# A change to a kernel

A Trainium2 kernel in raw Bass. Each change is traced through the code before it is run; then its result is given, and at the end why.

## The inputs

From the reference program:

~~~python
kernel_name = 'mk_adj_seq_d2_adj_r2_1f9991'
~~~

The reference program's inputs, by name, type and shape:

~~~text
x: float32 [16, 512, 256]
adj: int32 [16, 512, 512]
L0_gnn_Wq: float32 [2, 128, 256]
L0_gnn_bq: float32 [2, 128]
L0_gnn_Wk: float32 [2, 128, 256]
L0_gnn_bk: float32 [2, 128]
L0_gnn_Wc: float32 [2, 256, 256]
L0_gnn_ln_g: float32 [2, 256]
L0_gnn_ln_b: float32 [2, 256]
L1_gnn_Wq: float32 [256, 256]
L1_gnn_bq: float32 [256]
L1_gnn_Wk: float32 [256, 256]
L1_gnn_bk: float32 [256]
L1_gnn_Wv: float32 [256, 256]
L1_gnn_bv: float32 [256]
L1_gnn_Wo: float32 [256, 256]
L1_gnn_bo: float32 [256]
L1_gnn_gamma: float32 [256]
L1_gnn_beta: float32 [256]
~~~

## The kernel

This version passes the check below. Parts that the changes do not touch are left out, as marked.

~~~python
from contextlib import ExitStack
import concourse.bass as bass
from concourse import mybir
P = 128
NB, N, D = 16, 512, 256
F = 128
H, HD = 8, 32
NT = N // P
DC = D // P
LN_EPS = 1e-5
L0_SCALE = float(F) ** -0.5 / 256
L1_SCALE = float(HD) ** -0.5 / 256
MASKED = -1e33
UP = 16.0
NONE_LEFT = 1e28
SUM_FLOOR = 0.5
LOOP_SLOTS = [("H", 3, "i"), ("H", 4, "i"), ("H", 5, "i"), ("L", 0, "i+2"), ("H", 6, "i"), ("H", 7, "i"),
              ("H", 0, "i+1"), ("H", 1, "i+1"), ("H", 2, "i+1"), ("L", 1, "i+2")]
LOOPS = NB - 2
LOOP_TILES = len(LOOP_SLOTS) * NT
TAIL_SLOTS = [("H", h, "i") for h in range(3, 8)] + [("H", h, "i+1") for h in range(8)]
AHEAD = 4
PT_RING = 5
MASKS = 3
SBANKS = 3
LOOP_JOBS = [
# ... lines 27 to 46 left out
PRO_BLOCKS = [
    (3, [("L", 0, 0), ("L", 0, 1)],
     [("X", (0, 1), 0, 0), ("S", None, 0, 0), ("QK", (2, 0), 0, 0), ("XW", (1, 2), 0, 0)],
     [("D", None, 0, 0, (1,)),
      ("QK", (0, 1), 1, 0, (0, 0)),
      ("M", None, 1, 0, (0,)),
      ("N", None, 0, 0, (4,)),
      ("AV", (2, 0), 0, 0, (2, 2, 3, 3)),
      ("X", (1, 0), 0, 1, (7, 7)),
      ("AV", (2, 1), 1, 0, (6, 7, 7, 7)),
      ("XW", (1, 2), 1, 0, (3, 4)),
      ("B", (0, 1), 0, 0, (5,)),
      ("W", None, 0, 1, (2, 5)),
      ("W", None, 0, 2, (5, 6)),
      ("M", None, 1, 1, (0,)),
      ("N", None, 1, 0, (7,))]),
    (3, [("L", 1, 0)],
     [("QK", (0, 2), 0, 1), ("XW", (0, 1), 0, 1)],
     [("Z", (2,), 0, 0, (1,)),
      ("AV", (0, 1), 0, 1, (2, 3, 3, 3)),
      ("N", None, 0, 1, (3,))]),
    (3, [("L", 1, 1)],
     [("QK", (2, 0), 1, 1), ("XW", (1, 2), 1, 1), ("X", (0, 1), 0, 2)],
     [("QH", (2, 0), 0, 0, (0, 0)),
      ("QH", (1, 2), 0, 1, (1, 1)),
      ("C", (0,), 0, 0, (2,))]),
    (4, [("H", 0, 0), ("H", 1, 0), ("H", 2, 0)],
     [],
     [("V", (0, 2), 0, 0, (1, 3)),
      ("M", None, 2, 0, (3,)),
      ("M", None, 2, 1, (5,)),
      ("AV", (1, 2), 1, 1, (6, 8, None, None))]),
]
TAIL_JOBS = [
    ("AV", (1, 2), "i+1", 1, (None, None, 0, 0)),
    ("R", None, "i", 0, (3,)),
    ("N", None, "i+1", 1, (1,)),
    ("OG", (2, 0), "i", 0, (3, 4, 6)),
# ... lines 85 to 91 left out
    ("OG", (2, 0), "i+1", 0, (35, 37, 40)),
    ("R", None, "i+1", 1, (51,)),
    ("OG", (1, 2), "i+1", 1, (51, 51, 51)),
    ("WO", (0, 1), "i+1", 0, (51, 51)),
]
PRO_TILES = NT * sum(len(slots) for _, slots, _, _ in PRO_BLOCKS)
PARTS = {"AV": 4, "OG": 3, "R": 1, "N": 1, "S": 1, "B": 1, "Z": 1, "C": 1, "D": 1, "M": 1}
PRO_SLOTS = sum(len(slots) for _, slots, _, _ in PRO_BLOCKS)
LOOP_COPIES = [(), (3,), (3,), (), (3,), (), (1, 3), (3,), (), ()]
PRO_COPIES, TAIL_COPIES = [(3,)] * (PRO_SLOTS - 3) + [(1, 3)] * 3, [(3,)] * 5 + [(1, 3)] * 8
DVE_COPIES = PRO_COPIES + LOOP_COPIES * LOOPS + TAIL_COPIES
def graph_attention(nc, x, adj, l0, l1, out):
    fp32, fp16, bf16, i32 = mybir.dt.float32, mybir.dt.float16, mybir.dt.bfloat16, mybir.dt.int32
    ALU, ACT = mybir.AluOpType, mybir.ActivationFunctionType
# ... lines 106 to 109 left out
    with ctx:
        def sb(name, shape, dt=fp32):
            return ctx.enter_context(nc.sbuf_tensor(name, shape, dt))
        def sem(name):
            return ctx.enter_context(nc.semaphore(name))
# ... lines 115 to 119 left out
        wv1 = sb("wv1", [P, 2, DC, D], fp16)
# ... lines 121 to 131 left out
        bv1 = sb("bv1", [P, D])
        bv_wide = sb("bv_wide", [P, DC, P])
        gain = sb("gain", [P, 3, D])
        shift = sb("shift", [P, 3, D])
        ident = sb("ident", [P, P])
# ... lines 137 to 139 left out
        x2 = sb("x2", [P, NT, D])
# ... lines 141 to 149 left out
        y_l = sb("y_l", [P, NT, D])
# ... lines 151 to 154 left out
        pt_h = sb("pt_h", [P, PT_RING, NT, N])
# ... lines 156 to 173 left out
        rstd = {s: sb(f"rstd_{s}", [P, NT]) for s in "LF"}
        shift_wide = rb[:].rearrange("p (l c n) -> p l c n", l=2, c=DC)
        bo1 = ot[:, 1, 0:D]
        adj_next = stack[:].rearrange("p h a n -> p (h a n)").bitcast(i32)[:, 0:NT * N] \
            .rearrange("p (t n) -> p t n", t=NT)
        raw_flat = pt_h[:].rearrange("p h t n -> p (h t n)")
        raw, at = {}, 0
        for name, width in (("wq0", 2 * DC * F), ("wk0", 2 * DC * F), ("wc0", 2 * DC * D),
                            ("wq1", DC * D), ("wk1", DC * D), ("wv1", DC * D)):
            raw[name] = raw_flat[:, at:at + width]
            at += width
        ps_s = [ctx.enter_context(nc.psum_tensor(f"ps_s{n}", [P, N], fp32)) for n in range(SBANKS)]
        ps_t = [ctx.enter_context(nc.psum_tensor(f"ps_t{n}", [P, NT, P], fp32)) for n in range(2)]
        ps_j = [ctx.enter_context(nc.psum_tensor(f"ps_j{n}", [P, N], fp32)) for n in range(3)]
        bounce = nc.dram_tensor("bounce", [DC, 4, HD, 4, N], fp16).ap()
# ... lines 189 to 196 left out
        transposed, copied_act, copied_dve = sem("transposed"), sem("copied_act"), sem("copied_dve")
# ... lines 198 to 203 left out
        weights0_in, weights1_in, wide_ready = sem("weights0_in"), sem("weights1_in"), sem("wide_ready")
        biases0_in, biases_in, bias0_ready = sem("biases0_in"), sem("biases_in"), sem("bias0_ready")
        bias_sums, bias_ready = sem("bias_sums"), sem("bias_ready")
        bias_added = sem("bias_added")
        head_sums, head_added, head_bias_ready = sem("head_sums"), sem("head_added"), sem("head_bias_ready")
        bv_ready, bv_through, shift_ready = sem("bv_ready"), sem("bv_through"), sem("shift_ready")
        scaled, weights_hi, weights_ready = sem("scaled"), sem("weights_hi"), sem("weights_ready")
        hi_ready = {j: sem(f"{j}_hi_ready") for j in "QK"}
        lo_ready = {j: sem(f"{j}_lo_ready") for j in "QK"}
        bounced = [[sem(f"{j}_bounced{c}") for c in range(DC)] for j in "QK"]
        stacked = [sem(f"stacked{c}") for c in range(DC)]
        some_ready, r_l_ready = sem("some_ready"), sem("r_l_ready")
        r_h_ready, r_wide_ready = sem("r_h_ready"), sem("r_wide_ready")
# ... lines 217 to 230 left out
        FIRST = 2
# ... lines 232 to 234 left out
        N_BIASES_IN = 3
        N_WEIGHTS_IN = 2 + 2 * 3
        def slots_before(i):
            return sum(len(slots) for _, slots, _, _ in PRO_BLOCKS) + len(LOOP_SLOTS) * i
        def nth(b, l):
            if isinstance(b, int) and b + l == 1:
                return 2 if l else 1
            return 2 * b + l
        def l_buffer(b, l):
            return 1 if isinstance(b, int) and (b, l) == (1, 0) else l
        def q_and_k(b, l):
            if isinstance(b, int) and (b, l) == (1, 0):
                return xt2[:, 0], xt2[:, 1]
            return qt0[:], kt0[:]
        def by_dve(q, r):
            return r in DVE_COPIES[q]
        def copied(q, r):
            mine = [t for t in range(NT) if by_dve(q, t) == by_dve(q, r)]
            by_dve_before = sum(map(len, DVE_COPIES[:q]))
            before = by_dve_before if by_dve(q, r) else NT * q - by_dve_before
            return copied_dve if by_dve(q, r) else copied_act, before + mine.index(r) + 1
        def pt_of(b, n):
            return pt_h[:, (H * b + n) % PT_RING]
        def scores_bank(pos):
            return pos % SBANKS if pos < LOOP_TILES - 1 else 1
        def scores_since(pos):
            return next(d for d in range(1, LOOP_TILES) if scores_bank((pos - d) % LOOP_TILES) == scores_bank(pos))
        def dma_turn(b, l):
            return (None, 1)[b] + l if b < 2 else nth(b, l) - 1
        def wait_xt(eng, b, l):
            if b == 0:
                eng.wait_ge(x_lo, 2 * (l + 1))
            else:
                eng.wait_ge(xt_in, 16 * dma_turn(b, l))
        def wait_xt2(eng, b):
            if b == 0:
                eng.wait_ge(x_lo, 6)
            else:
                eng.wait_ge(xt2_in, 16 * b)
        def x_parts(l, half):
            return [xt2[:, a, half] if l == 2 else xt[:, l_buffer(0, l), a, half] for a in range(2)]
        def x_tile(b):
            return x2 if isinstance(b, int) and b == 1 else x0
        def x_loaded(b):
            if early(b, 2):
                return (x_in, 16) if b == 0 else (x1_in, 16)
            return x_in, 16 * b
        def adj_tile(b, h):
            return (adj_next if b == 1 else adj_t)[:, 2 * h:2 * h + 2]
        def adj_loaded(b, h):
            return (adj1_in, 32) if b == 1 else (adj_in[h], 16 * max(b, 1))
        def in_pairs(b):
            return b < NB - 1
        def early(count, n):
            return isinstance(count, int) and count < n
        def settle(eng):
            eng.sem_inc(waits_passed, 1)
# ... lines 292 to 301 left out
            def named(rows, i):
                graph_of = {"i": i, "i+1": i + 1, "i+2": i + 2, "i+3": i + 3}
                rows = [tuple(graph_of.get(v, v) if isinstance(v, str) else v for v in row) for row in rows]
                return [row for row in rows if NB not in row[2:3]]
            def before_loop_body(i):
                if i == 0:
                    return from_prologue
                return {bank: occupants for bank, occupants in block(0, (), jobs=named(LOOP_JOBS, i - 1)).in_bank.items()}
# ... lines 310 to 315 left out
        class block:
            def __init__(self, q0, slots, pre=(), jobs=(), last=(), before=False, after=None, at=0, ahead=AHEAD, prev=None):
                self.q0, self.slots, self.before, self.after, self.at = q0, slots, before, after, at
                self.n, self.ahead, self.prev = len(slots) * NT, ahead, prev
# ... lines 320 to 330 left out
            def occupy(self, name, banks, b, l, half):
                if banks is None:
                    return ()
                if name == "B":
                    before = sum((self.in_bank.get(bank, ()) for bank in banks), ())
                    self.in_bank.update({bank: ((name, b, l, 0),) for bank in banks})
                    return before
                side = half // 2 if name in ("AV", "OG") else half
                before = self.in_bank.get(banks[side], ())
                self.in_bank[banks[side]] = ((name, b, l, side),)
                return before
            def tile(self, k):
                s, r = k // NT, k % NT
                if s < 0:
                    return None if self.prev is None else (self.q0 + s, r, *self.prev, None)
                pos = (self.at + k) % LOOP_TILES
                if s < len(self.slots):
                    return (self.q0 + s, r, *self.slots[s], pos)
                return None if self.after is None else (self.q0 + s, r, *self.after, pos)
            def tiles_at(self, k, ahead):
                first = not self.before and k == 0
                ks = range(0 if first else k + ahead, k + ahead + 1)
                return [t for t in map(self.tile, ks) if t is not None]
            def slot_of(self, kind, n, b):
                for s, (kind_, n_, b_) in enumerate(self.slots):
                    same_graph = b is b_ or (isinstance(b, int) and isinstance(b_, int) and b == b_)
                    if (kind_, n_) == (kind, n) and same_graph:
                        return self.q0 + s
                return self.q0 - 1
            def late_jobs(self, k):
                got = list(self.jobs.get(k - 1, ()))
                return got + (list(self.jobs.get(k, ())) if k >= self.n - 1 else [])
        PART_PAIRS = ((0, 0), (0, 1), (1, 0))
        split_weights = [
            [(raw["wq0"][:, l * DC * F:(l + 1) * DC * F], lambda a, l=l: wq0[:, a, l].rearrange("p c f -> p (c f)"), F),
             (raw["wk0"][:, l * DC * F:(l + 1) * DC * F], lambda a, l=l: wk0[:, a, l].rearrange("p c f -> p (c f)"), F),
             (raw["wc0"][:, l * DC * D:(l + 1) * DC * D], lambda a, l=l: wc0[:, a, l].rearrange("p c f -> p (c f)"), D)]
            for l in range(2)]
# ... lines 369 to 375 left out
        def _(sp):
            def load_adj(b, h):
                if not early(b, 2):
                    sp.wait_ge(mask_ready, 2 * (0 if early(b, 3) else b - 1) + h + 1)
                    settle(sp)
                sp.dma_start(adj_tile(b, h), adj_v[b][:, 2 * h:2 * h + 2]).then_inc(adj_loaded(b, h)[0], 16)
            def load_raw(name, src, done_in):
                sp.dma_start(raw[name].rearrange("p (c e) -> p c e", c=DC),
                             src.rearrange("(c p) e -> p c e", p=P)).then_inc(done_in, 16)
            def load_layer(l, done_in):
                for name, src, width in (("wq0", l0["Wq"], F), ("wk0", l0["Wk"], F), ("wc0", l0["Wc"], D)):
                    sp.dma_start(raw[name][:, l * DC * width:(l + 1) * DC * width].rearrange("p (c f) -> p c f", c=DC),
                                 src[l].rearrange("(c p) f -> p c f", p=P)).then_inc(done_in, 16)
            def load_x(b):
                if not early(b, 2):
                    sp.wait_ge(y_ready["L"], 2 * nth(0 if early(b, 3) else b - 1, 0) + 2)
                    settle(sp)
                sp.dma_start(x_tile(b)[:], x_v[b]).then_inc(x_loaded(b)[0], 16)
            def turn_x(b, l):
                L = nth(b, l)
# ... lines 396 to 400 left out
                if early(b, 2) and l == 1:
                    sp.wait_ge(done["XW"], 2 * L)
                    settle(sp)
                elif not early(b, 2):
                    sp.wait_ge(done["XW"], 2 * (L - 1))
                    settle(sp)
                if dma_turn(b, l) > 1:
# ... lines 408 to 412 left out
            def turn_x2(b):
                sp.wait_ge(ys_ready, dma_turn(b, 1))
                settle(sp)
                if not early(b, 1):
                    sp.wait_ge(done["V"], 2 * b)
                    settle(sp)
                    sp.wait_ge(done["K"], DC * b)
                    settle(sp)
                sp.dma_start_transpose(xt2[:].rearrange("p a c (t n) -> p (a c t) n", n=P),
                                       ys[:].rearrange("p a c t k -> p (a c t k)")).then_inc(xt2_in, 16)
# ... lines 423 to 497 left out
        def _(pool):
# ... lines 499 to 504 left out
            def rstd_of(s, c):
                pool.wait_ge(moments_ready[s], c + 1)
                pool.tensor_tensor(rstd[s][:], var_eps[s][:], minus_half[:], ALU.pow).then_inc(rstd_ready[s], 1)
            def gain_and_shift(s, c, y, norm, dst):
                g = gain[:, norm:norm + 1, :].to_broadcast([P, NT, D])
                h = shift[:, norm:norm + 1, :].to_broadcast([P, NT, D])
                pool.tensor_tensor(dst[:], y[:], g, ALU.mult).then_inc(gained[s], 1)
                pool.wait_ge(gained[s], c + 1)
                if norm == 1 and early(c, 3):
                    pool.wait_ge(shift_ready, 1)
                pool.tensor_tensor(dst[:], dst[:], h, ALU.add).then_inc(ln_done[s], 1)
            def split(src, dst, high, ready, n):
                src = src[:].rearrange("p t (c k) -> p c t k", c=DC)
                pool.tensor_copy(dst[:, 0], src).then_inc(high, 1)
                if ready is not None:
                    pool.wait_ge(high, n + 1)
                    pool.tensor_tensor(dst[:, 1], src, dst[:, 0], ALU.subtract).then_inc(ready, 1)
            def split_x(b):
                pool.wait_ge(*x_loaded(b))
                settle(pool)
                if not early(b, 2):
                    pool.wait_ge(xt_in, 16 * dma_turn(b - 1, 0))
                    settle(pool)
                split(x_tile(b), xs, xs_hi, xs_ready, b - 1)
            def split_y(b, l):
                rstd_of("L", nth(b, l))
                pool.wait_ge(normed["L"], nth(b, l) + 1)
                settle(pool)
                if b == 0:
                    return
                if b > 1:
                    pool.wait_ge(xt2_in, 16 * (b - 1))
                    settle(pool)
                if l == 1:
                    pool.wait_ge(xt_in, 16 * dma_turn(b, 1))
                    settle(pool)
                split(y_l, ys, ys_hi, ys_ready, dma_turn(b, l) - 1)
            def layer_norm_l0(b, l, dst):
                split_y(b, l)
                gain_and_shift("L", nth(b, l), y_l, l, dst)
            def split_wo():
                pool.tensor_scalar(wo1[:], wo1[:], UP, None, ALU.mult).then_inc(wo_up, 1)
                pool.wait_ge(wo_up, 1)
                pool.tensor_copy(wo_h[:, 0], wo1[:]).then_inc(wo_hi, 1)
                pool.wait_ge(wo_hi, 1)
                pool.tensor_tensor(wo_h[:, 1], wo1[:], wo_h[:, 0], ALU.subtract).then_inc(wo_ready, 1)
            def split_o(b, g):
                pool.wait_ge(ot_ready, FIRST + 2 * b + g + 1)
                settle(pool)
                if not early(b, 1):
                    pool.wait_ge(done["WO"], 2 * b)
                    settle(pool)
                pool.tensor_copy(ot_h[:, 0, g], ot[:, g]).then_inc(ot_hi, 1)
                pool.wait_ge(ot_hi, 2 * b + g + 1)
                pool.tensor_tensor(ot_h[:, 1, g], ot[:, g], ot_h[:, 0, g], ALU.subtract).then_inc(ot_lo, 1)
            def residual(b):
                pool.wait_ge(ln_done["L"], 2 * NB if isinstance(b, int) and b == NB - 1 else 2 * b + 3)
                settle(pool)
                pool.tensor_copy(y_f[:], x2[:]).then_inc(xres_ready, 1)
            def finish(b):
                rstd_of("F", b)
# ... lines 566 to 580 left out
            pool.wait_ge(bo_added, 1)
            layer_norm_l0(0, 0, x1)
            split_y(1, 0)
            pool.tensor_tensor(y_f[:], y_l[:], gain[:, 0:1, :].to_broadcast([P, NT, D]), ALU.mult)\
                .then_inc(gained["L"], 1)
            split_x(2)
            pool.wait_ge(y_ready["L"], 2 * nth(0, 1) + 2)
            settle(pool)
            pool.wait_ge(gained["L"], nth(1, 0) + 1)
            pool.tensor_tensor(x1[:], y_f[:], shift[:, 0:1, :].to_broadcast([P, NT, D]), ALU.add)\
                .then_inc(ln_done["L"], 1)
            layer_norm_l0(0, 1, x2)
            for i in range(LOOPS - 1):
                residual(i)
                layer_norm_l0(i + 1, 1, x2)
                split_o(i, 0)
                layer_norm_l0(i + 2, 0, x1)
                split_x(i + 3)
# ... lines 599 to 614 left out
        def _(pe):
            def bank(index, occupants):
                for name, b, l, half in occupants:
                    if name == "B":
                        pe.wait_ge(bias_ready, 1)
                    if name == "Z":
                        pe.wait_ge(head_bias_ready, 1)
                    if name == "X":
                        pe.wait_ge(x_lo, 2 * l + half + 1)
                    if name == "C":
                        pe.wait_ge(shift_ready, 1)
                    if name == "QK":
                        pe.wait_ge(qk_ready, 2 * nth(b, l) + half + 1)
                    if name == "XW":
                        pe.wait_ge(xw_ready, 2 * nth(b, l) + half + 1)
                    if name == "AV":
                        pe.wait_ge(y_ready["L"], 2 * nth(b, l) + half + 1)
                    if name == "QH":
                        pe.wait_ge(lo_ready["QK"[half]], DC * b + l + 1)
                    if name == "V":
                        pe.wait_ge(v_ready, 2 * b + half + 1)
                    if name == "OG":
                        pe.wait_ge(rb_ready if half else ot_ready, FIRST + 2 * b + l + 1)
                    if name == "WO":
                        pe.wait_ge(y_ready["F"], FIRST + 2 * b + half + 1)
                return ps_j[index]
            def scores(q, r, kind, n, b, pos):
# ... lines 642 to 646 left out
                if kind == "L":
                    if r == 0:
                        pe.wait_ge(qk_ready, 2 * nth(b, n) + 2)
                    q_t, k_t = q_and_k(b, n)
                    for n_, (a, c) in enumerate(PART_PAIRS):
# ... lines 652 to 659 left out
            def split_product(dst, lhs, rhs, chunks=DC, more=False):
                terms = [(a, c, e) for e in range(chunks) for a, c in PART_PAIRS]
                for n, (a, c, e) in enumerate(terms):
                    last = pe.matmul(dst, lhs(a, e), rhs(c, e), start=n == 0,
                                     stop=n == len(terms) - 1 and not more)
                return last
            def transposes(q, r, kind, n, b, pos, before_last):
                pe.wait_ge(exps, NT * q + r + 1)
                if before_last is not None and before_last[2] == "L":
                    r_, l, b_ = before_last[1], before_last[3], before_last[4]
                    pe.wait_ge(pt_lo_ready, NT * nth(b_, l) + r_ + 1)
                if not early(NT * q + r, 2):
                    pe.wait_ge(*(copied(q, r - 2) if r >= 2 else copied(q - 1, r + 2)))
                for t in range(NT):
                    last = pe.transpose(ps_t[r % 2][:, t], probs[:, r, t * P:(t + 1) * P], ident[:])
                last.then_inc(transposed, 1)
            def job(name, banks, b, l, half, before, blk_):
                L = nth(b, l)
                def shift_through(sums, n, w, c0, shift_n):
                    for c in range(DC):
                        last = pe.matmul(sums[:, n:n + 1], w(c)[:, c0:c0 + P],
                                         shift_c[:, shift_n, c:c + 1], start=c == 0, stop=c == DC - 1)
                    return last
                if name == "X":
                    if half == 0:
                        if l == 0:
                            pe.wait_ge(x_in, 16)
                        else:
                            pe.wait_ge(normed["L"], nth(0, l - 1) + 1)
                    out_bank = bank(banks[half], before)
                    for t in range(NT):
# ... lines 691 to 702 left out
                        last = shift_through(sums, n, lambda c: raw[raw_n][:, (DC + c) * F:(DC + c + 1) * F], 0, 0)
                    last.then_inc(bias_sums, 1)
                if name == "Z":
                    sums = bank(banks[0], before)
                    for n, raw_n in enumerate(("wq1", "wk1")):
                        for g in range(DC):
                            shift_through(sums, 2 * n + g, lambda c: raw[raw_n][:, c * D:(c + 1) * D], g * P, 1)
                    pe.wait_ge(biases_in, 16 * N_BIASES_IN)
                    for g in range(DC):
                        for c in range(DC):
                            pe.matmul(sums[:, 4 + g:5 + g], raw["wv1"][:, c * D + g * P:c * D + (g + 1) * P],
                                      shift_c[:, 1, c:c + 1], start=c == 0, stop=False)
                        last = pe.matmul(sums[:, 4 + g:5 + g], bv1[0:1, g * P:(g + 1) * P], ident[0:1, 0:1],
                                         start=False, stop=True)
                    last.then_inc(head_sums, 1)
                if name == "C":
                    out_bank = bank(banks[0], before)
                    pe.wait_ge(bv_ready, 1)
                    pe.wait_ge(wo_up, 1)
                    for g in range(DC):
                        last = pe.matmul(out_bank[:, 0:D], bv_wide[:, g], wo1[:, g], start=g == 0, stop=g == DC - 1)
                    last.then_inc(bv_through, 1)
                if name == "QK":
                    wait_xt(pe, b, l)
                    if early(b, 2) and half == 0:
                        pe.wait_ge(weights_ready, l + 1)
                    out_bank = bank(banks[half], before)
                    w = (wq0, wk0)[half]
                    last = split_product(out_bank[:], lambda a, c: w[:, a, l, c], lambda a, c: xt[:, l_buffer(b, l), a, c])
                    last.then_inc(done["QK"], 1)
                if name == "AV":
                    r = half
# ... lines 735 to 739 left out
                    last = split_product(out_bank[:, at:at + D], lambda a, t: pt_l[:, a, t, r * P:(r + 1) * P],
                                         lambda a, t: xw[:, a, t], NT)
                    last.then_inc(done["AV"], 1)
                if name == "XW":
                    wait_xt(pe, b, l)
                    out_bank = bank(banks[half], before)
                    if early(b, 1) and l == 1:
                        pe.wait_ge(bias_ready, 1)
                    for t in range(2):
                        at = (2 * half + t) * P
                        last = split_product(out_bank[:, t * D:(t + 1) * D], lambda a, c: xt[:, l_buffer(b, l), a, c, at:at + P],
                                             lambda a, c: wc0[:, a, l, c], more=l == 1)
                        if l == 1:
                            last = pe.matmul(out_bank[:, t * D:(t + 1) * D], mean_64[:], bx1[:],
                                             start=False, stop=True)
                    last.then_inc(done["XW"], 1)
                if name == "QH":
                    wait_xt2(pe, b)
                    if early(b, 1) and half == 0:
                        pe.wait_ge(weights_in, 16 * N_WEIGHTS_IN)
                        pe.wait_ge(weights_ready, 3)
                    out_bank = bank(banks[half], before)
                    w = (wq1, wk1)[half]
                    last = split_product(out_bank[:], lambda a, c: w[:, a, c, l * P:(l + 1) * P],
                                         lambda a, c: xt2[:, a, c])
                    last.then_inc(done["QK"[half]], 1)
                if name == "V":
                    wait_xt2(pe, b)
# ... lines 768 to 813 left out
            def walk(b_):
                for j in b_.pre:
                    job(*j, b_)
                for k in range(b_.n):
# ... lines 818 to 822 left out
                    transposes(*b_.tile(k), b_.tile(k - 2))
# ... lines 824 to 832 left out
        def _(act):
            def exp(q, r, kind, n, b, pos):
                tile = NT * q + r
                act.wait_ge(masked, tile + 1)
                if not early(tile, 4):
                    act.wait_ge(transposed, tile - 3)
                nm, total = (nm_l, sum_l) if kind == "L" else (nm_h, sum_h)
                n = l_buffer(b, n) if kind == "L" else n
                act.activation(probs[:, r], masked_s[:, r], ACT.Exp, bias=nm[:, n, r:r + 1], scale=-1.0,
                               accum_out=total[:, n, r:r + 1]).then_inc(exps, 1)
            def copy_tile(q, r, kind, n, b, pos):
                act.wait_ge(transposed, NT * q + r + 1)
                dst = (pt_l[:, 0] if kind == "L" else pt_of(b, n))[:, :, r * P:(r + 1) * P]
                act.activation(dst, ps_t[r % 2][:], ACT.Copy).then_inc(copied_act, 1)
            def job(name, banks, b, l, half, before, blk_):
                L = nth(b, l)
                if name == "S":
                    act.wait_ge(weights0_in, 16 * N_WEIGHTS0_IN)
                    for full, part, _ in split_weights[0]:
                        act.activation(part(0), full, ACT.Copy, scale=UP).then_inc(weights_hi, 1)
                    act.wait_ge(bias0_ready, 1)
                if name == "W" and half == 0:
                    act.wait_ge(scaled, 1)
                    for full, part, width in split_weights[l]:
                        for c in range(DC):
                            at = slice(c * width, (c + 1) * width)
                            act.activation(part(0)[:, at], full[:, at], ACT.Copy, scale=gain_up[:, l - 1, c:c + 1])\
                                .then_inc(weights_hi, 1)
                if name == "R":
                    act.wait_ge(r_h_ready, 2 * b + l + 1)
                    act.wait_ge(done["RB"], FIRST + 2 * b + l)
                    act.activation(r_wide.rearrange("p t h d -> p h t d"),
                                   r_h[:].unsqueeze(3).to_broadcast([P, 4, NT, HD]), ACT.Copy)\
                        .then_inc(r_wide_ready, 1)
                if banks is None or name in "BCZ":
                    return
                bank = ps_j[banks[half % 2]][:]
                if name == "X":
                    act.wait_ge(x_turned, 2 * l + half + 1)
                    act.activation(x_parts(l, half)[0], bank, ACT.Copy).then_inc(x_hi, 1)
                if name == "QK":
                    act.wait_ge(done["QK"], 2 * L + half + 1)
                    dst, bias = q_and_k(b, l)[half], (bq0, bk0)[half]
                    if early(b, 1) and l == 1:
                        act.wait_ge(bias_ready, 1)
                    act.activation(dst[:, 0], bank, ACT.Identity, bias=bias[:, l:l + 1]).then_inc(qk_hi, 1)
                if name == "XW":
                    act.wait_ge(done["XW"], 2 * L + half + 1)
                    act.activation(xw[:, 0, 2 * half:2 * half + 2].rearrange("p t e -> p (t e)"), bank, ACT.Copy,
                                   scale=1 / UP)\
                        .then_inc(xw_hi, 1)
                if name == "V":
                    act.wait_ge(done["V"], 2 * b + half + 1)
                    act.activation(v1[:, b % 2, 2 * half:2 * half + 2].rearrange("p t d -> p (t d)"), bank, ACT.Copy,
                                   scale=1 / UP).then_inc(v_ready, 1)
                if name == "QH":
                    act.wait_ge(done["QK"[half]], DC * b + l + 1)
                    if not early(b, 1):
                        act.wait_ge(bounced[half][l], 16 * b)
                    bias = (bq1, bk1)[half]
                    if early(b, 1):
                        act.wait_ge(head_bias_ready, 1)
                    act.activation(parts[:, l, 2 * half], bank, ACT.Identity, bias=bias[:, l:l + 1])\
                        .then_inc(hi_ready["QK"[half]], 1)
                if name == "OG" and half == 2:
                    g = l
                    act.wait_ge(done["RB"], FIRST + 2 * b + g + 1)
                    act.wait_ge(ot_ready, FIRST + 2 * b + g)
                    act.activation(rb[:], ps_j[banks[1]][:], ACT.Copy).then_inc(rb_ready, 1)
            def walk(b_):
                for j in b_.pre:
                    job(*j, b_)
                for k in range(b_.n):
                    for t in b_.tiles_at(k, b_.ahead - 2):
                        exp(*t)
                    copy_now(b_, k)
                    for j in b_.late_jobs(k):
                        job(*j, b_)
            def copy_now(b_, k):
                t = b_.tile(k)
                if not by_dve(*t[:2]):
                    copy_tile(*t)
# ... lines 915 to 917 left out
        def _(dve):
# ... lines 919 to 934 left out
            def copy_tile(q, r, kind, n, b, pos):
                dve.wait_ge(transposed, NT * q + r + 1)
                dst = (pt_l[:, 0] if kind == "L" else pt_of(b, n))[:, :, r * P:(r + 1) * P]
                dve.tensor_copy(dst, ps_t[r % 2][:]).then_inc(copied_dve, 1)
            def low_tile(q, r, kind, n, b, pos):
                dve.wait_ge(transposed, NT * q + r + 1)
                dve.wait_ge(*copied(q, r))
                at = slice(r * P, (r + 1) * P)
                low_part(pt_l[:, 1, :, at], ps_t[r % 2][:], pt_l[:, 0, :, at], pt_lo_ready)
# ... lines 944 to 958 left out
            def low_part(dst, full, high, ready):
                dve.tensor_tensor(dst, full, high, ALU.subtract).then_inc(ready, 1)
            def low_weights(n):
                for m, (full, part, width) in enumerate(split_weights[n]):
                    if n == 0:
                        dve.wait_ge(weights_hi, m + 1)
                        last = dve.scalar_tensor_tensor(part(1), full, UP, part(0), ALU.mult, ALU.subtract)
                    else:
                        for c in range(DC):
                            at = slice(c * width, (c + 1) * width)
                            dve.wait_ge(weights_hi, 3 + (3 * (n - 1) + m) * DC + c + 1)
                            last = dve.scalar_tensor_tensor(part(1)[:, at], full[:, at], gain_up[:, n - 1, c:c + 1],
                                                            part(0)[:, at], ALU.mult, ALU.subtract)
                last.then_inc(weights_ready, 1)
            def make_mask(b, h):
                dve.wait_ge(*adj_loaded(b, h))
                settle(dve)
                dve.tensor_scalar(masks[b % MASKS][:, 2 * h:2 * h + 2], adj_tile(b, h), 0.0, MASKED, ALU.is_equal,
                                  ALU.mult).then_inc(mask_ready, 1)
            def job(name, banks, b, l, half, before, blk_):
                L = nth(b, l)
                if name == "S":
                    dve.wait_ge(biases0_in, 16 * N_BIASES0_IN)
                    dve.tensor_scalar(bq0[:, 0:1], bq0[:, 0:1], UP, None, ALU.mult)
                    dve.tensor_scalar(bk0[:, 0:1], bk0[:, 0:1], UP, None, ALU.mult).then_inc(bias0_ready, 1)
                    low_weights(0)
                    make_mask(0, 0)
                    make_mask(0, 1)
                if name == "D":
                    dve.wait_ge(weights1_in, 16 * N_WEIGHTS1_IN)
                    dve.tensor_scalar(gain_up[:], gain_c[:], UP, None, ALU.mult).then_inc(scaled, 1)
                    dve.tensor_copy(shift_wide, shift_c[:].unsqueeze(3).to_broadcast([P, 2, DC, P]))\
                        .then_inc(wide_ready, 1)
                if name == "B":
                    dve.wait_ge(bias_sums, 1)
                    wide, sums = (ps_j[bank][:] for bank in banks)
                    dve.tensor_tensor(bq0[:, 1:2], bq0[:, 1:2], sums[:, 0:1], ALU.add)
                    dve.tensor_tensor(bk0[:, 1:2], bk0[:, 1:2], sums[:, 1:2], ALU.add).then_inc(bias_added, 1)
                    dve.wait_ge(bias_added, 1)
                    for bias in (bq0[:, 1:2], bk0[:, 1:2]):
# ... lines 999 to 1004 left out
                if name == "Z":
                    dve.wait_ge(biases_in, 16 * N_BIASES_IN)
                    dve.wait_ge(head_sums, 1)
                    sums = ps_j[banks[0]]
                    dve.tensor_tensor(bq1[:], bq1[:], sums[:, 0:2], ALU.add)
                    dve.tensor_tensor(bk1[:], bk1[:], sums[:, 2:4], ALU.add).then_inc(head_added, 1)
                    dve.tensor_copy(bv_wide[:], sums[:, 4:6].unsqueeze(2).to_broadcast([P, DC, P])).then_inc(bv_ready, 1)
                    dve.wait_ge(head_added, 1)
                    dve.tensor_scalar(bq1[:], bq1[:], UP, None, ALU.mult)
                    dve.tensor_scalar(bk1[:], bk1[:], UP, None, ALU.mult).then_inc(head_bias_ready, 1)
                if name == "C":
                    dve.wait_ge(bv_through, 1)
                    dve.wait_ge(bo_added, 1)
                    dve.scalar_tensor_tensor(shift[:, 1], ps_j[banks[0]][:, 0:D], 1 / UP, shift[:, 1], ALU.mult,
                                             ALU.add).then_inc(shift_ready, 1)
                if name == "W" and half == 1:
                    dve.wait_ge(scaled, 1)
                    low_weights(l)
                if name == "M":
                    make_mask(b, l)
                if name in "SDBCZWM":
                    return
                if name == "N":
                    dve.wait_ge(rstd_ready["L"], L + 1)
                    for t in range(NT):
                        last = dve.tensor_scalar(y_l[:, t], y_l[:, t], minus_mean["L"][:, t:t + 1],
                                                 rstd["L"][:, t:t + 1], ALU.add, ALU.mult)
                    last.then_inc(normed["L"], 1)
                    return
                if name == "R":
                    g = l
                    G = 2 * b + g
# ... lines 1037 to 1056 left out
                if name == "AV" and half % 2 == 1:
                    if half == 1:
                        dve.wait_ge(done["AV"], NT * L + 2)
                        dve.wait_ge(exps, NT * (blk_.slot_of("L", l, b) + 1))
                        dve.tensor_scalar(some_l[:], sum_l[:, l_buffer(b, l)], SUM_FLOOR, None, ALU.max).then_inc(some_ready, 1)
# ... lines 1062 to 1068 left out
                        else:
                            dve.wait_ge(ln_done["L"], nth(b, 0) + 1)
                    dve.wait_ge(done["AV"], NT * L + half + 1)
                    src = x1 if l else x_tile(b)
                    for t in range(2):
# ... lines 1074 to 1085 left out
                if name == "OG" and half == 2:
                    g = l
                    dve.wait_ge(done["O"], 2 * (2 * b + g + 1))
                    dve.wait_ge(rb_ready, FIRST + 2 * b + g + 1)
                    dve.tensor_tensor(ot[:, g], ps_j[banks[0]][:], rb[:], ALU.mult).then_inc(ot_ready, 1)
                if name == "WO":
                    dve.wait_ge(done["WO"], 2 * b + half + 1)
# ... lines 1093 to 1096 left out
            def walk(b_):
                for j in b_.pre:
                    job(*j, b_)
                for k in range(b_.n):
                    for t in b_.tiles_at(k, b_.ahead - 1):
                        mask(*t)
                    t = b_.tile(k)
# ... lines 1104 to 1122 left out
def kernel(**inputs):
# ... lines 1124 to 1129 left out
    def dram(name, a):
        a = _np.ascontiguousarray(a)
        arrays[name] = a
        return nc.dram_tensor(name, a.shape, _mybir.dt.from_np(a.dtype), kind="ExternalInput").ap()
    def arr(name):
        return _np.asarray(inputs[name])
# ... lines 1136 to 1160 left out
    out = nc.dram_tensor("out_dram", arrays["x_dram"].shape, _mybir.dt.float32, kind="ExternalOutput").ap()
# ... lines 1162 to 1165 left out
~~~

## The check

Each version is built for the chip and then run in the instruction-level simulator with its race detector on. The run must end, and the outputs must be finite and agree with the reference within bounds. A version can fail by a data race, a semaphore race, a deadlock, NaN or inf, wrong values, a read of memory that it has not written, or a refusal by the build. The simulator fills memory that was never written with NaN and refuses most reads of bytes that still belong to an earlier tile.

## Change 1, to the kernel above

~~~diff
--- before.py
+++ after.py
@@ -56,26 +56,26 @@
       ("AV", (2, 1), 1, 0, (6, 7, 7, 7)),
       ("XW", (1, 2), 1, 0, (3, 4)),
       ("B", (0, 1), 0, 0, (5,)),
-      ("W", None, 0, 1, (2, 5)),
-      ("W", None, 0, 2, (5, 6)),
-      ("M", None, 1, 1, (0,)),
-      ("N", None, 1, 0, (7,))]),
+      ("W", None, 0, 1, (3, 7)),
+      ("W", None, 0, 2, (7, None)),
+      ("M", None, 1, 1, (0,))]),
     (3, [("L", 1, 0)],
      [("QK", (0, 2), 0, 1), ("XW", (0, 1), 0, 1)],
-     [("Z", (2,), 0, 0, (1,)),
-      ("AV", (0, 1), 0, 1, (2, 3, 3, 3)),
-      ("N", None, 0, 1, (3,))]),
+     [("Z", (2,), 0, 0, (0,)),
+      ("N", None, 1, 0, (1,)),
+      ("W", None, 0, 2, (None, 1)),
+      ("AV", (0, 1), 0, 1, (2, 3, 3, 3))]),
     (3, [("L", 1, 1)],
-     [("QK", (2, 0), 1, 1), ("XW", (1, 2), 1, 1), ("X", (0, 1), 0, 2)],
-     [("QH", (2, 0), 0, 0, (0, 0)),
-      ("QH", (1, 2), 0, 1, (1, 1)),
-      ("C", (0,), 0, 0, (2,))]),
+     [("QK", (2, 0), 1, 1), ("N", None, 0, 1), ("XW", (1, 2), 1, 1), ("X", (0, 1), 0, 2), ("QH", (2, 0), 0, 0)],
+     [("QH", (1, 2), 0, 1, (2, 3))]),
     (4, [("H", 0, 0), ("H", 1, 0), ("H", 2, 0)],
      [],
-     [("V", (0, 2), 0, 0, (1, 3)),
+     [("V", (0, 1), 0, 0, (1, 3)),
       ("M", None, 2, 0, (3,)),
       ("M", None, 2, 1, (5,)),
-      ("AV", (1, 2), 1, 1, (6, 8, None, None))]),
+      ("U", (2,), 0, 0, (4,)),
+      ("C", (0,), 0, 0, (6,)),
+      ("AV", (1, 2), 1, 1, (8, 10, None, None))]),
 ]
 TAIL_JOBS = [
     ("AV", (1, 2), "i+1", 1, (None, None, 0, 0)),
@@ -95,7 +95,8 @@
     ("WO", (0, 1), "i+1", 0, (51, 51)),
 ]
 PRO_TILES = NT * sum(len(slots) for _, slots, _, _ in PRO_BLOCKS)
-PARTS = {"AV": 4, "OG": 3, "R": 1, "N": 1, "S": 1, "B": 1, "Z": 1, "C": 1, "D": 1, "M": 1}
+PROMPT = {("QK", 1, 0, 0), ("QK", 1, 0, 1), ("W", 0, 1, 0)}
+PARTS = {"AV": 4, "OG": 3, "R": 1, "N": 1, "S": 1, "B": 1, "Z": 1, "U": 1, "C": 1, "D": 1, "M": 1}
 PRO_SLOTS = sum(len(slots) for _, slots, _, _ in PRO_BLOCKS)
 LOOP_COPIES = [(), (3,), (3,), (), (3,), (), (1, 3), (3,), (), ()]
 PRO_COPIES, TAIL_COPIES = [(3,)] * (PRO_SLOTS - 3) + [(1, 3)] * 3, [(3,)] * 5 + [(1, 3)] * 8
@@ -207,6 +208,7 @@
         bias_added = sem("bias_added")
         head_sums, head_added, head_bias_ready = sem("head_sums"), sem("head_added"), sem("head_bias_ready")
         bv_ready, bv_through, shift_ready = sem("bv_ready"), sem("bv_through"), sem("shift_ready")
+        weights0_ready, bv_sums = sem("weights0_ready"), sem("bv_sums")
         scaled, weights_hi, weights_ready = sem("scaled"), sem("weights_hi"), sem("weights_ready")
         hi_ready = {j: sem(f"{j}_hi_ready") for j in "QK"}
         lo_ready = {j: sem(f"{j}_lo_ready") for j in "QK"}
@@ -358,8 +360,10 @@
                         return self.q0 + s
                 return self.q0 - 1
             def late_jobs(self, k):
-                got = list(self.jobs.get(k - 1, ()))
-                return got + (list(self.jobs.get(k, ())) if k >= self.n - 1 else [])
+                def prompt(j):
+                    return (j[0], *j[2:5]) in PROMPT
+                got = [j for j in self.jobs.get(k - 1, ()) if not prompt(j)]
+                return got + [j for j in self.jobs.get(k, ()) if k >= self.n - 1 or prompt(j)]
         PART_PAIRS = ((0, 0), (0, 1), (1, 0))
         split_weights = [
             [(raw["wq0"][:, l * DC * F:(l + 1) * DC * F], lambda a, l=l: wq0[:, a, l].rearrange("p c f -> p (c f)"), F),
@@ -584,12 +588,13 @@
             pool.tensor_tensor(y_f[:], y_l[:], gain[:, 0:1, :].to_broadcast([P, NT, D]), ALU.mult)\
                 .then_inc(gained["L"], 1)
             split_x(2)
+            split_y(0, 1)
             pool.wait_ge(y_ready["L"], 2 * nth(0, 1) + 2)
             settle(pool)
             pool.wait_ge(gained["L"], nth(1, 0) + 1)
             pool.tensor_tensor(x1[:], y_f[:], shift[:, 0:1, :].to_broadcast([P, NT, D]), ALU.add)\
                 .then_inc(ln_done["L"], 1)
-            layer_norm_l0(0, 1, x2)
+            gain_and_shift("L", nth(0, 1), y_l, 1, x2)
             for i in range(LOOPS - 1):
                 residual(i)
                 layer_norm_l0(i + 1, 1, x2)
@@ -619,6 +624,8 @@
                         pe.wait_ge(bias_ready, 1)
                     if name == "Z":
                         pe.wait_ge(head_bias_ready, 1)
+                    if name == "U":
+                        pe.wait_ge(bv_ready, 1)
                     if name == "X":
                         pe.wait_ge(x_lo, 2 * l + half + 1)
                     if name == "C":
@@ -706,15 +713,18 @@
                     sums = bank(banks[0], before)
                     for n, raw_n in enumerate(("wq1", "wk1")):
                         for g in range(DC):
-                            shift_through(sums, 2 * n + g, lambda c: raw[raw_n][:, c * D:(c + 1) * D], g * P, 1)
+                            last = shift_through(sums, 2 * n + g, lambda c: raw[raw_n][:, c * D:(c + 1) * D], g * P, 1)
+                    last.then_inc(head_sums, 1)
+                if name == "U":
+                    sums = bank(banks[0], before)
                     pe.wait_ge(biases_in, 16 * N_BIASES_IN)
                     for g in range(DC):
                         for c in range(DC):
-                            pe.matmul(sums[:, 4 + g:5 + g], raw["wv1"][:, c * D + g * P:c * D + (g + 1) * P],
+                            pe.matmul(sums[:, g:1 + g], raw["wv1"][:, c * D + g * P:c * D + (g + 1) * P],
                                       shift_c[:, 1, c:c + 1], start=c == 0, stop=False)
-                        last = pe.matmul(sums[:, 4 + g:5 + g], bv1[0:1, g * P:(g + 1) * P], ident[0:1, 0:1],
+                        last = pe.matmul(sums[:, g:1 + g], bv1[0:1, g * P:(g + 1) * P], ident[0:1, 0:1],
                                          start=False, stop=True)
-                    last.then_inc(head_sums, 1)
+                    last.then_inc(bv_sums, 1)
                 if name == "C":
                     out_bank = bank(banks[0], before)
                     pe.wait_ge(bv_ready, 1)
@@ -724,8 +734,10 @@
                     last.then_inc(bv_through, 1)
                 if name == "QK":
                     wait_xt(pe, b, l)
-                    if early(b, 2) and half == 0:
-                        pe.wait_ge(weights_ready, l + 1)
+                    if early(b, 2) and l == 0:
+                        pe.wait_ge(weights0_ready, half + 1)
+                    if early(b, 2) and l == 1 and half == 0:
+                        pe.wait_ge(weights_ready, 1)
                     out_bank = bank(banks[half], before)
                     w = (wq0, wk0)[half]
                     last = split_product(out_bank[:], lambda a, c: w[:, a, l, c], lambda a, c: xt[:, l_buffer(b, l), a, c])
@@ -743,6 +755,8 @@
                 if name == "XW":
                     wait_xt(pe, b, l)
                     out_bank = bank(banks[half], before)
+                    if early(L, 1):
+                        pe.wait_ge(weights0_ready, 3)
                     if early(b, 1) and l == 1:
                         pe.wait_ge(bias_ready, 1)
                     for t in range(2):
@@ -757,7 +771,7 @@
                     wait_xt2(pe, b)
                     if early(b, 1) and half == 0:
                         pe.wait_ge(weights_in, 16 * N_WEIGHTS_IN)
-                        pe.wait_ge(weights_ready, 3)
+                        pe.wait_ge(weights_ready, 2)
                     out_bank = bank(banks[half], before)
                     w = (wq1, wk1)[half]
                     last = split_product(out_bank[:], lambda a, c: w[:, a, c, l * P:(l + 1) * P],
@@ -864,7 +878,7 @@
                     act.activation(r_wide.rearrange("p t h d -> p h t d"),
                                    r_h[:].unsqueeze(3).to_broadcast([P, 4, NT, HD]), ACT.Copy)\
                         .then_inc(r_wide_ready, 1)
-                if banks is None or name in "BCZ":
+                if banks is None or name in "BCZU":
                     return
                 bank = ps_j[banks[half % 2]][:]
                 if name == "X":
@@ -963,13 +977,15 @@
                     if n == 0:
                         dve.wait_ge(weights_hi, m + 1)
                         last = dve.scalar_tensor_tensor(part(1), full, UP, part(0), ALU.mult, ALU.subtract)
+                        last.then_inc(weights0_ready, 1)
                     else:
                         for c in range(DC):
                             at = slice(c * width, (c + 1) * width)
                             dve.wait_ge(weights_hi, 3 + (3 * (n - 1) + m) * DC + c + 1)
                             last = dve.scalar_tensor_tensor(part(1)[:, at], full[:, at], gain_up[:, n - 1, c:c + 1],
                                                             part(0)[:, at], ALU.mult, ALU.subtract)
-                last.then_inc(weights_ready, 1)
+                if n:
+                    last.then_inc(weights_ready, 1)
             def make_mask(b, h):
                 dve.wait_ge(*adj_loaded(b, h))
                 settle(dve)
@@ -978,10 +994,10 @@
             def job(name, banks, b, l, half, before, blk_):
                 L = nth(b, l)
                 if name == "S":
+                    low_weights(0)
                     dve.wait_ge(biases0_in, 16 * N_BIASES0_IN)
                     dve.tensor_scalar(bq0[:, 0:1], bq0[:, 0:1], UP, None, ALU.mult)
                     dve.tensor_scalar(bk0[:, 0:1], bk0[:, 0:1], UP, None, ALU.mult).then_inc(bias0_ready, 1)
-                    low_weights(0)
                     make_mask(0, 0)
                     make_mask(0, 1)
                 if name == "D":
@@ -1008,10 +1024,12 @@
                     sums = ps_j[banks[0]]
                     dve.tensor_tensor(bq1[:], bq1[:], sums[:, 0:2], ALU.add)
                     dve.tensor_tensor(bk1[:], bk1[:], sums[:, 2:4], ALU.add).then_inc(head_added, 1)
-                    dve.tensor_copy(bv_wide[:], sums[:, 4:6].unsqueeze(2).to_broadcast([P, DC, P])).then_inc(bv_ready, 1)
                     dve.wait_ge(head_added, 1)
                     dve.tensor_scalar(bq1[:], bq1[:], UP, None, ALU.mult)
                     dve.tensor_scalar(bk1[:], bk1[:], UP, None, ALU.mult).then_inc(head_bias_ready, 1)
+                if name == "U":
+                    dve.wait_ge(bv_sums, 1)
+                    dve.tensor_copy(bv_wide[:], ps_j[banks[0]][:, 0:2].unsqueeze(2).to_broadcast([P, DC, P])).then_inc(bv_ready, 1)
                 if name == "C":
                     dve.wait_ge(bv_through, 1)
                     dve.wait_ge(bo_added, 1)
@@ -1022,7 +1040,7 @@
                     low_weights(l)
                 if name == "M":
                     make_mask(b, l)
-                if name in "SDBCZWM":
+                if name in "SDBCZUWM":
                     return
                 if name == "N":
                     dve.wait_ge(rstd_ready["L"], L + 1)
~~~

### Trace

1. The diff in order.
 - PRO_BLOCKS: both `W` rows move, with W(0,2) half 1 now in block 1. N(1,0) goes to block 1, and N(0,1) and QH(0,0) into block 2's `pre`. V moves to banks (0,1). A new `U` sits on bank 2 at 4, `C` on bank 0 at 6, and AV(1,1) at 8 and 10.
 - PROMPT, PARTS["U"], and `late_jobs` serving prompt jobs at k itself.
 - Semaphores `weights0_ready`, `bv_sums`.
 - GpSimd: `split_y(0, 1)` earlier; `gain_and_shift` alone later.
 - TensorE: `bank` case U; Z split into Z and U (U reads `raw["wv1"]`); QK, XW and QH waits changed.
 - ScalarE: skip list gains U.
 - VectorE: `low_weights` increments, `S` order, U's `bv_wide` copy.

2. Do the weight counts still close? `low_weights(0)` does `last.then_inc(weights0_ready, 1)` for m = 0, 1, 2, so it reaches 3. QK with l = 0 waits for `half + 1`, 1 for wq0 and 2 for wk0; the first XW waits for 3. `weights_ready` is now incremented for n = 1 and 2 only, reaching 2. QK with l = 1 waits for 1 and QH for 2. On ScalarE, W(0,1) precedes W(0,2), so `weights_hi` indices 3..8 and 9..14 keep their order. The counts match.

3. Can the new `S` order deadlock? ScalarE issues three `weights_hi` increments before it waits on `bias0_ready`; VectorE needs only those three from ScalarE, and the bias loads (`biases0_in`), then scales the biases and increments `bias0_ready`. No cycle.

4. Can the moved N(0,1) and `split_y(0, 1)` stall? nth(0,1) = 2, so N waits for `rstd_ready` 3. GpSimd supplies increments 1 and 2 through graph 0 layer 0 and `split_y(1, 0)`, then 3 in the moved call. That call needs `moments_ready` 3 from the layer-1 AV of graph 0 in block 1. N(1,0) comes earlier in that block and waits only for 2. The later wait, `y_ready` 6, is not needed for the third increment. With b = 0, `split_y` returns before touching `ys`. The statistics lines are left out; the printed waits form no cycle.

5. `late_jobs`: are jobs dropped or doubled? A prompt job at k is taken at k and filtered at k + 1. At k = n - 1 every job of that k is taken once. W(0,1) half 0 at 3 is taken at 3; W(0,2) half 0 at 7 in an 8-tile block is taken at 7. Its `None` half 1 belongs to block 1 at k = 1. Nothing is lost.

6. Bank 2 for U: the last occupant is QH(l=1, half 1), whose bank is (1,2)[1] = 2, so `bank` waits for `lo_ready["K"]` ≥ 2. U writes columns 0 and 1 as two sequential groups, and VectorE reads `[:, 0:2]` after `bv_sums`. A later AV in bank 2 gets `bv_ready` through the new case. C takes bank 0 after V half 0 (`v_ready`), and waits for `bv_ready` itself. PSUM closes.

7. Which SBUF bytes does U read, and when are they overwritten? `raw` is a view of `pt_h`. Its widths are 512, 512, 1024, 512, 512, 512, so `raw["wv1"]` is floats 3072..3583. One `pt_h` slot is NT*N = 2048 floats, so wv1 lies in slot 1 at offset 1024..1535, which is the whole t = 2 row of 512. Both are fp32.

8. Who writes slot 1? Block 3 has heads 0, 1, 2 of graph 0, with tiles k = 0..3, 4..7, 8..11. For head 1, `(H * b + n) % PT_RING` = 1. Tile k = 4 is head 1, r = 0; `dst` is `[:, :, 0:128]`. Its t = 2 part is floats 3072..3199, exactly `raw["wv1"][:, 0:128]`, the stationary operand of U's first matmul (g = 0, c = 0). r = 1 hits 3200..3327 (g = 1, c = 0). Before the change these matmuls belonged to Z in block 1, before any head tile. Now U is at k = 4 in block 3.

9. Does U precede tile 4's transposes on TensorE? The lines of `walk` around `transposes(*b_.tile(k), b_.tile(k - 2))` are left out. The schedule constrains them: in block 0, AV(1,0) has parts (6, 7, 7, 7), and part 3 reads `pt_l[:, a, t, 3*P:4*P]`, which the copy of tile 7 writes after tile 7's transposes. Block 1's AV likewise uses tile 3 at k = 3. With jobs(k) ahead of transposes(k), this part would have to read unwritten data or wait for work queued behind itself. The printed schedule therefore puts jobs(k) after transposes(k). A separate early path for U cannot be excluded in the unseen lines, but none is printed.

10. Does a wait then hold the copy back? Tile 4's r = 0 is not in (1, 3), so ScalarE copies it. `copy_tile` has one wait: `act.wait_ge(transposed, NT * q + r + 1)`, met when tile 4's transposes finish, before U's matmuls. At k = 4 ScalarE does exp of tile 6, `copy_now`, then late jobs. Earlier work includes late jobs of k = 2, V half 0 at k = 1 among them, all before U. U's only announcement is `bv_sums`, awaited by VectorE's U job, which at k = 4 is late and thus served at k = 5. It cannot gate ScalarE's copy of tile 4.

11. Does in-order TensorE help? The Trainium skill's TensorE page says matmuls start and complete in program order. This puts U's completion after the transposes, which is the wrong side: the `transposed` increment does not cover U. The skill's overview states that engines run in parallel and synchronise only through semaphores. U's read of floats 3072..3199 and ScalarE's write of the same floats are unordered.

12. Other readers of the part of `raw` in slot 1: Z reads wq1 and wk1 in block 1, and W(0,2) half 1 ends in block 1, so both are well before head 1. Only U moved into the range where its source is reused.

13. Weighing: the counts, the PSUM banks and the queue order close. The one open item is U at k = 4 against ScalarE's copy of head 1, tile 0, in the wv1 bytes. With jobs after transposes it is unordered on every schedule, and the race detector should report it before any value comparison; wrong `bv_wide` values would be the secondary effect. The remaining doubt is the unseen order in `walk`. The forecast is a data race.

Verdict before the run: it fails with a data race (chance of passing: 17 in 100).

### Result

The version failed with a data race.

~~~text
RaceCondition: Single-core race (core 0)
WRITE(pt_h) without proper synchronization with prior op READ(pt_h) which is PE instruction #524, but this WRITE is only synchronized with PE instructions through #522.
Prior Instruction I-2999 :  PE Matmult wait:S[biases_in]>=48 out=[dt.float32@ps_j2_set:[[512, 128], [1, 1]]] in=[dt.float32@shift_c_set+2:[[4, 128], [1, 1]], dt.float32@pt_h_set+3072:[[10240, 128], [1, 128]]] start_tensor_calc=True stop_tensor_calc=False tile_size=(128, 128) tile_position=(0, 0) 
Current Instruction I-14152 : ACT Activation wait:S[transposed]>=21 out=[dt.float32@pt_h_set+2048:[[10240, 128], [512, 4], [1, 128]]] in=[dt.float32@ps_t0_set:[[512, 128], [1, 512]], 0, 1, 0] func=ActivationFunctionType.Copy  update:S[copied_act]++1
~~~

## Trying a fix

Steps 7 to 11 found it. PE #524 is U's first matmul, reading `raw["wv1"]` at `pt_h_set+3072`; the ACT copy waits for `transposed` >= 21, so q = 5, r = 0, head 1. Its write from +2048, four runs of 128 with step 512, includes +3072, and its wait reaches only #522.

~~~diff
--- before.py
+++ after.py
@@ -74,5 +74,5 @@
       ("M", None, 2, 0, (3,)),
       ("M", None, 2, 1, (5,)),
-      ("U", (2,), 0, 0, (4,)),
+      ("U", (2,), 0, 0, (3,)),
       ("C", (0,), 0, 0, (6,)),
       ("AV", (1, 2), 1, 1, (8, 10, None, None))]),
~~~

At k = 3 the U matmuls precede tile 4's transposes in TensorE's queue. The copy's existing wait for `transposed` >= 21 then covers every read of wv1, as do the later waits of r = 1 to 3. Head 0 writes only slot 0. Bank 2 is still guarded by `lo_ready["K"]`, and C and AV still follow `bv_ready`. The remaining risks are the unseen order in `walk` and a fault in the other moved jobs that this race hid. Chance of passing: 85 in 100.

The patched version passed the check.

The run bears out that the race is gone and that no second fault shows in the check; it was not run on a chip. The patch cures the fault: `U` reads wv1 before tile 4's transposes, so the existing `transposed` wait covers the read. It gives up one tile of the delay that the change gave `U`. That tile order rests on left-out lines of `walk`, as the forecast concedes.

## Why change 1 failed

The deciding rule is that a wait covers only the work in front of the increment it counts. `transposed` is incremented by a tile's last transpose, so a matmul queued behind those transposes is outside the count. The Trainium skill's TensorE page, which has matmuls complete in program order, gives the other half: a read queued in front of them is inside it.

In the original kernel `Z` made these reads in block 1. TensorE's order then put them before head 1's transposes.

A chip would be exposed too: no semaphore holds the copy back until `U` has read, so `bv_wide` could be formed from overwritten weights (not run).

The trace in hindsight. The forecast was right. Steps 7 to 11 decided it, and their numbers hold: wv1 lies in slot 1, and the `transposed` wait of the copy of head 1's r = 0 tile stops short of `U`.

Step 9 inferred from AV part positions that jobs follow transposes, since `walk` is partly left out; the message bears it out for `U` at k = 4. Step 10 rested on VectorE's unseen job order for when `U` is served there; neither the message nor the pass of the patched version settles that, but the race does not need it.

To carry over. When a TensorE job that reads a view of a reused ring buffer is moved later, compute its slot and check that a wait ahead of that slot's next write still covers the moved read. The increment that it counts may come from the read's own matmul, from later TensorE work, or from another engine that has itself waited for one of these.
